# Reworked prologue, half-by-half residual product, direct bias load and split last output block in a raw-semaphore conditioned RNN kernel

A Trainium2 kernel in raw Bass, reviewed for correctness before it was run.

## The reference

~~~python
import numpy as np
import jax
import jax.numpy as jnp
def _softmax(x, axis=-1):
    return jax.nn.softmax(x, axis=axis)
def _gelu(x):
    return jax.nn.gelu(x, approximate=True)
def _silu(x):
    return jax.nn.silu(x)
def _sigmoid(x):
    return jax.nn.sigmoid(x)
def _layernorm(x, axis=-1, eps=1e-05):
    m = jnp.mean(x, axis=axis, keepdims=True)
    v = jnp.var(x, axis=axis, keepdims=True)
    return (x - m) / jnp.sqrt(v + eps)
def _scatter_add(tgt, idx, src, axis=0):
    return tgt.at[idx].add(src)
def _segment_sum(src, seg, n):
    return jax.ops.segment_sum(src, seg, n)
kernel_name = 'mk_cond_resid_d2_seqx_r4_fd4b69'
def setup_inputs(seed: int=0):
    np.random.seed(seed)
    _w = jnp.asarray
    def _rec_inputs():
        import jax
        import jax.numpy as jnp
        _rk = jax.random.key(seed)
        x = -0.000125 + 0.9999 * jax.random.normal(jax.random.fold_in(_rk, 1), (4, 512, 256), jnp.float32)
        _lenS = 512 - jax.random.randint(jax.random.fold_in(_rk, 7), (4,), 0, max(1, 512 // 4) + 1, jnp.int32)
        _lenS2 = 512 - jax.random.randint(jax.random.fold_in(_rk, 8), (4,), 0, max(1, 512 // 4) + 1, jnp.int32)
        cond_1024 = 0.00513981 + 1.0024 * jax.random.normal(jax.random.fold_in(_rk, 11), (4, 256), jnp.float32)
        return (x, cond_1024)
    x, cond_1024 = _rec_inputs()
    def _L0_cond_setup():
        import jax, jax.numpy as jnp
        import numpy as np
        IN_FEATURES = 256
        OUT_FEATURES = 256
        BATCH = 32
        SEQ = 256
        EPS = 1e-08
        key = jax.random.key(seed)
        k1, k2, k3 = jax.random.split(key, 3)
        Efou = jax.random.normal(k1, (BATCH, SEQ, IN_FEATURES), dtype=jnp.float32)
        y = jax.random.normal(k2, (BATCH, IN_FEATURES), dtype=jnp.float32)
        weight = jax.random.normal(k3, (IN_FEATURES, OUT_FEATURES), dtype=jnp.float32)
        return {'Efou': Efou, 'y': y, 'weight': weight}
    _L0_cond_all = _L0_cond_setup()
    _L0_cond_in = {k: v for k, v in _L0_cond_all.items() if k in ('weight',)}
    del _L0_cond_all
    def _L1_cond_setup():
        import jax, jax.numpy as jnp
        import numpy as np
        N, T, D, H = (128, 128, 256, 256)
        key = jax.random.key(seed)
        k1, k2, k3, k4 = jax.random.split(key, 4)
        x = jax.random.normal(k1, (N, T, D), dtype=jnp.float32)
        h0 = jax.random.normal(k2, (N, H), dtype=jnp.float32)
        Wx = jax.random.normal(k3, (D, H), dtype=jnp.float32) / np.sqrt(D)
        Wh = jax.random.normal(k4, (H, H), dtype=jnp.float32) / np.sqrt(H)
        b = jnp.zeros((H,), dtype=jnp.float32)
        return {'x': x, 'h0': h0, 'Wx': Wx, 'Wh': Wh, 'b': b}
    _L1_cond_all = _L1_cond_setup()
    _L1_cond_in = {k: v for k, v in _L1_cond_all.items() if k in ('Wx', 'Wh', 'b')}
    del _L1_cond_all
    return {'x': x, 'cond_1024': cond_1024, 'L0_cond_weight': _L0_cond_in['weight'], 'L1_cond_Wx': _L1_cond_in['Wx'], 'L1_cond_Wh': _L1_cond_in['Wh'], 'L1_cond_b': _L1_cond_in['b']}
def reference(x, cond_1024, L0_cond_weight, L1_cond_Wx, L1_cond_Wh, L1_cond_b):
    import jax
    import jax.numpy as jnp
    def _L0_cond_ref(Efou, y, weight):
        import jax, jax.numpy as jnp
        import numpy as np
        IN_FEATURES = 256
        OUT_FEATURES = 256
        BATCH = 32
        SEQ = 256
        EPS = 1e-08
        scale = 1.0 / np.sqrt(np.float32(weight.shape[0]))
        ys = y * scale
        d = jax.lax.rsqrt(jnp.einsum('bi,io->bo', ys * ys, weight * weight) + EPS)
        out = jnp.einsum('bsi,io->bso', Efou * ys[:, None, :], weight) * d[:, None, :]
        return out
    def _L1_cond_ref(x, h0, Wx, Wh, b):
        import jax, jax.numpy as jnp
        import numpy as np
        N, T, D, H = (128, 128, 256, 256)
        xp = jnp.einsum('ntd,dh->nth', x, Wx) + b
        def step(prev_h, xp_t):
            next_h = jnp.tanh(xp_t + prev_h @ Wh)
            return (next_h, next_h)
        _, hs = jax.lax.scan(step, h0, jnp.swapaxes(xp, 0, 1))
        return jnp.swapaxes(hs, 0, 1)
    x = x + _L0_cond_ref(x, cond_1024, L0_cond_weight)
    x = x + _L1_cond_ref(x, cond_1024, L1_cond_Wx, L1_cond_Wh, L1_cond_b)
    return x
_drawn_inputs = setup_inputs
def setup_inputs(seed=0):
    import zlib
    import numpy as np
    out = dict(_drawn_inputs(seed))
    spreads = {'L1_cond_b': (0.0, 0.1)}
    factors = {}
    for name, (base, spread) in spreads.items():
        noise = np.random.default_rng([zlib.crc32(name.encode()), seed]).standard_normal(out[name].shape)
        drawn = base * np.exp(spread * noise) if base else spread * noise
        out[name] = jnp.asarray(drawn.astype(out[name].dtype))
    for name, factor in factors.items():
        out[name] = (out[name] * factor).astype(out[name].dtype)
    return out
~~~

## The kernel before

This version passed the check below.

~~~python
from contextlib import ExitStack
import concourse.bass as bass
from concourse import mybir
F32 = mybir.dt.float32
BF16 = mybir.dt.bfloat16
ALU = mybir.AluOpType
ACT = mybir.ActivationFunctionType
P = 128
Q = 32
QUADS = P // Q
BANK = 512
EPS = 1e-8
DMA = 16
WINDOW = 7
FILL_EVEN, FILL_ODD, FILL_PIECE, FILL_TRANSPOSES = 640,352,32,96
X_TRANSPOSE = 0
X_COPY = 1
LINEAR = (4, 6, 8, 10)
OUT_TRANSPOSE = 14
OUT_COPY, OUT_FREE = 15, 30
INPUT = (16, 18, 20, 22)
SEED_TAIL = (1, 2)
SEED_HEAD = (27, 28)
def build_cond_residual_rnn(nc, x, cond, w0, wx, wh, bias, out):
    B, T, D = x.shape
    HALVES = D // P
    L = P // B
    BLOCKS = T // L
    HL = L // 2
    PAD = (WINDOW - 1) * B
    SLOTS = L // 2
    assert HALVES == 2 and D == HALVES * P and T == BLOCKS * L and L % 4 == 0 and BLOCKS >= 4
    assert SEED_HEAD[0] // 2 + 1 - (WINDOW - 1) >= SLOTS // 2
    ctx = ExitStack()
    with ctx:
        def sb(name, shape, dtype=F32):
            return ctx.enter_context(nc.sbuf_tensor(name, shape, dtype))
        def bank(name):
            return ctx.enter_context(nc.psum_tensor(name, [P, BANK], F32))
        def sem(name):
            return ctx.enter_context(nc.semaphore(name))
        w0_sb = sb("w0_sb", [P, HALVES, D])
        wx_sb = sb("wx_sb", [P, HALVES, D])
        wh_sb = sb("wh_sb", [P, HALVES, D])
        w0_sq = sb("w0_sq", [P, HALVES, D])
        bias_rows = sb("bias_rows", [HALVES, P])
        bias_t = sb("bias_t", [P, HALVES])
        ident = sb("ident", [P, P])
        zeros = sb("zeros", [P, BANK], BF16)
        cond_rows = sb("cond_rows", [B, D])
        ys = sb("ys", [P, HALVES, B])
        ys_sq = sb("ys_sq", [P, HALVES, B])
        energy = sb("energy", [P, HALVES, B])
        minus_half = sb("minus_half", [P, HALVES, B])
        demod = sb("demod", [P, HALVES, B])
        tanh_probe = sb("tanh_probe", [1, 1])
        x_rows = sb("x_rows", [P, 2, D])
        x_t = sb("x_t", [P, HALVES, B, L])
        xs_t = sb("xs_t", [P, HALVES, B, L])
        lin_t = sb("lin_t", [P, HALVES, B, L])
        x2_next = sb("x2_next", [P, HALVES, B, L])
        x2_now = sb("x2_now", [P, HALVES, B, L])
        h_t = sb("h_t", [P, HALVES, PAD + L * B])
        sum_t = sb("sum_t", [P, HALVES, B, L])
        out_rows = sb("out_rows", [P, D])
        z = [[bank(f"z{half}_{parity}") for parity in ("even", "odd")] for half in range(HALVES)]
        rows_ps = bank("rows_ps")
        lin_ps = bank("lin_ps")
        input_ps = bank("input_ps")
        idle_ps = bank("idle_ps")
        xt_ps, out_ps = rows_ps[:, 0:D], rows_ps[:, D:2 * D]
        cond_ps = lin_ps[:, 0:HALVES * B]
        bias_ps = lin_ps[:, HALVES * B:HALVES * (B + 1)]
        energy_ps = input_ps[:, 0:HALVES * B]
        cond_loaded = sem("cond_loaded")
        w0_loaded = sem("w0_loaded")
        wx_loaded = sem("wx_loaded")
        wh_loaded = sem("wh_loaded")
        bias_loaded = sem("bias_loaded")
        x_first_loaded = sem("x_first_loaded")
        x_loaded = sem("x_loaded")
        zeros_set = sem("zeros_set")
        h_padded = sem("h_padded")
        ident_zeroed = sem("ident_zeroed")
        ident_ready = sem("ident_ready")
        minus_half_set = sem("minus_half_set")
        tanh_loaded = sem("tanh_loaded")
        cond_transposed = sem("cond_transposed")
        bias_ready = sem("bias_ready")
        ys_ready = sem("ys_ready")
        ys_sq_ready = sem("ys_sq_ready")
        w0_sq_ready = sem("w0_sq_ready")
        energy_summed = sem("energy_summed")
        energy_ready = sem("energy_ready")
        demod_ready = sem("demod_ready")
        z_opened = sem("z_opened")
        z_ready = [sem("z0_ready"), sem("z1_ready")]
        h_ready = [sem("h0_ready"), sem("h1_ready")]
        z_seeded = sem("z_seeded")
        x_transposed = sem("x_transposed")
        x_t_ready = sem("x_t_ready")
        xs_ready = sem("xs_ready")
        lin_summed = sem("lin_summed")
        lin_ready = sem("lin_ready")
        x2_ready = sem("x2_ready")
        x2_kept = sem("x2_kept")
        input_summed = sem("input_summed")
        sum_ready = sem("sum_ready")
        out_transposed = sem("out_transposed")
        out_rows_ready = sem("out_rows_ready")
        out_stored = sem("out_stored")
        assert X_TRANSPOSE < LINEAR[0] and LINEAR[-1] < OUT_TRANSPOSE < INPUT[0] and INPUT[-1] < SEED_HEAD[0]
        def blocks(engine, block):
            block(0, True, False)
            with nc.Fori(1, BLOCKS - 1, engines=(engine.engine,), hint_back_edge=True) as i:
                block(i, False, False)
            block(BLOCKS - 1, False, True)
        def token_rows(dram, t0):
            return dram[:, bass.ds(t0, L), :]
        def split_rows(w):
            return w.rearrange("(k p) n -> p k n", p=P)
        block_ctx = ctx.enter_context(nc.Block())
        @block_ctx.sync
        def _(sp):
            sp.dma_start(cond_rows[:], cond).then_inc(cond_loaded, DMA)
            sp.dma_start(x_rows[:, 1, :], token_rows(x, 0)).then_inc(x_first_loaded, DMA)
            sp.dma_start(bias_rows[:], bias.rearrange("(h p) -> h p", p=P)).then_inc(bias_loaded, DMA)
            sp.dma_start(x_rows[:, 0, :], token_rows(x, L)).then_inc(x_loaded, DMA)
            def load(i):
                sp.wait_ge(x_transposed, i + 2)
                sp.dma_start(x_rows[:, 0, :], token_rows(x, (i + 2) * L)).then_inc(x_loaded, DMA)
            def store(i):
                sp.wait_ge(out_rows_ready, i + 1)
                sp.dma_start(token_rows(out, i * L), out_rows[:]).then_inc(out_stored, DMA)
            load(0)
            with sp.Fori(1, BLOCKS - 2) as i:
                load(i)
                store(i - 1)
            for i in range(BLOCKS - 3, BLOCKS):
                store(i)
            sp.wait_ge(out_stored, DMA * BLOCKS)
        @block_ctx.gpsimd
        def _(pool):
            nc.gpsimd.memset(ident[:], 0.0).then_inc(ident_zeroed, 1)
            nc.gpsimd.memset(minus_half[:], -0.5).then_inc(minus_half_set, 1)
            pool.wait_ge(ident_zeroed, 1)
            nc.gpsimd.affine_select(out=ident[:], in_=ident[:], compare_op=ALU.not_equal, fill=1.0,
                                    base=0, pattern=[[-1, P]], channel_multiplier=1).then_inc(ident_ready, 1)
            nc.gpsimd.memset(h_t[:, :, 0:PAD], 0.0).then_inc(h_padded, 1)
            nc.gpsimd.memset(h_t[:, :, (L - 1) * B:PAD + (L - 1) * B], 0.0).then_inc(h_padded, 1)
            pool.dma_start(wh_sb[:], split_rows(wh)).then_inc(wh_loaded, DMA)
            pool.wait_ge(minus_half_set, 1)
            pool.wait_ge(energy_ready, 1)
            nc.gpsimd.tensor_tensor(demod[:], energy[:], minus_half[:], ALU.pow).then_inc(demod_ready, 1)
        @block_ctx.tensor
        def _(pe):
            def stream_zeros(columns):
                while columns > 0:
                    n = min(columns, BANK)
                    nc.tensor.matmul(idle_ps[0:Q, 0:n], zeros[:, 0:Q], zeros[:, 0:n], start=True, stop=True,
                                     tile_position=(0, 0))
                    columns -= n
            def transpose_x(slot):
                for k in range(HALVES):
                    last = nc.tensor.transpose(xt_ps[:, k * P:(k + 1) * P], x_rows[:, slot, k * P:(k + 1) * P],
                                               ident[:])
                last.then_inc(x_transposed, 1)
            def transpose_out():
                for half in range(HALVES):
                    last = nc.tensor.transpose(out_ps[:, half * P:(half + 1) * P],
                                               sum_t[:, half].rearrange("p b t -> p (b t)"), ident[:])
                last.then_inc(out_transposed, 1)
            def by_tiles(dst, weights, half, moving, **flags):
                for q in range(QUADS):
                    at = half * P + Q * q
                    last = nc.tensor.matmul(dst[Q * q:Q * (q + 1), :], weights[:, at:at + Q], moving,
                                            tile_position=(0, Q * q), **flags)
                return last
            PIECES = [(half, k) for half in range(HALVES) for k in range(HALVES)]
            def piece_of_product(dst, weights, tokens, half, k):
                return by_tiles(dst[:, half * P:(half + 1) * P], weights[:, k], half,
                                tokens[:, k].rearrange("p b t -> p (b t)"), start=(k == 0), stop=(k == HALVES - 1))
            def whole_product(dst, weights, tokens):
                for half in range(HALVES):
                    for k in range(HALVES):
                        last = nc.tensor.matmul(dst[:, half * P:(half + 1) * P], weights[:, k, half * P:(half + 1) * P],
                                                tokens[:, k].rearrange("p b t -> p (b t)"),
                                                start=(k == 0), stop=(k == HALVES - 1))
                return last
            pe.wait_ge(zeros_set, 1)
            for half in range(HALVES):
                for parity in range(2):
                    for q in range(QUADS):
                        last = nc.tensor.matmul(z[half][parity][Q * q:Q * (q + 1), 0:PAD + SLOTS * B], zeros[:, 0:Q],
                                                zeros[:, 0:PAD + SLOTS * B], start=True, stop=True,
                                                tile_position=(0, Q * q))
            last.then_inc(z_opened, 1)
            stream_zeros(1280)
            pe.wait_ge(ident_ready, 1)
            pe.wait_ge(cond_loaded, DMA)
            for k in range(HALVES):
                last = nc.tensor.transpose(cond_ps[:, k * B:(k + 1) * B], cond_rows[:, k * P:(k + 1) * P],
                                           ident[0:B, 0:B])
            last.then_inc(cond_transposed, 1)
            stream_zeros(1408)
            pe.wait_ge(x_first_loaded, DMA)
            transpose_x(1)
            stream_zeros(0)
            pe.wait_ge(ys_sq_ready, 1)
            pe.wait_ge(w0_sq_ready, 1)
            for half in range(HALVES):
                for k in range(HALVES):
                    last = by_tiles(energy_ps[:, half * B:(half + 1) * B], w0_sq[:, k], half, ys_sq[:, k],
                                    start=(k == 0), stop=(k == HALVES - 1))
            last.then_inc(energy_summed, 1)
            pe.wait_ge(bias_loaded, DMA)
            nc.tensor.transpose(bias_ps, bias_rows[:], ident[0:HALVES, 0:HALVES]).then_inc(cond_transposed, 1)
            stream_zeros(128)
            pe.wait_ge(bias_ready, 1)
            pe.wait_ge(xs_ready, 1)
            whole_product(lin_ps, w0_sb, xs_t).then_inc(lin_summed, 1)
            stream_zeros(3072)
            pe.wait_ge(wx_loaded, DMA)
            pe.wait_ge(x2_ready, 1)
            whole_product(input_ps, wx_sb, x2_next).then_inc(input_summed, 1)
            pe.wait_ge(wh_loaded, DMA)
            pe.wait_ge(h_padded, 2)
            stream_zeros(1024)
            ORDERS = ([(0, 0), (0, 1), (1, 0), (1, 1)], [(0, 0), (1, 0), (0, 1), (1, 1)])
            def block(i, first, last_block):
                for s in range(L):
                    if first and s < 2:
                        pe.wait_ge(z_seeded, s + 1)
                    if s in (SEED_TAIL[0] + 1, SEED_TAIL[1] + 1):
                        pe.wait_ge(z_seeded, 4 * i + 3 + SEED_TAIL.index(s - 1))
                    if not last_block and s in (SEED_HEAD[0] + 1, SEED_HEAD[1] + 1):
                        pe.wait_ge(z_seeded, 4 * i + 5 + SEED_HEAD.index(s - 1))
                    h_end = PAD + B * ((s - 1) % L + 1)
                    z_end = PAD + B * (s // 2 + 1)
                    waited = set()
                    for k, half in ORDERS[s % 2]:
                        if k not in waited:
                            pe.wait_ge(h_ready[k], i * L + s + 1)
                            waited.add(k)
                        last = by_tiles(z[half][s % 2][:, z_end - WINDOW * B:z_end], wh_sb[:, k], half,
                                        h_t[:, k, h_end - WINDOW * B:h_end], start=False, stop=True,
                                        skip_group_check=True)
                        if k == HALVES - 1:
                            last.then_inc(z_ready[half], 1)
                    if last_block and s == L - 1:
                        continue
                    fill = FILL_EVEN if s % 2 == 0 else FILL_ODD
                    if not last_block:
                        if s == X_TRANSPOSE:
                            pe.wait_ge(x_loaded, DMA * (i + 1))
                            transpose_x(0)
                            fill = FILL_TRANSPOSES
                        if s == LINEAR[0]:
                            pe.wait_ge(xs_ready, i + 2)
                        if s == INPUT[0]:
                            pe.wait_ge(x2_ready, i + 2)
                        if s in LINEAR:
                            last = piece_of_product(lin_ps, w0_sb, xs_t, *PIECES[LINEAR.index(s)])
                            fill = FILL_PIECE
                        if s in INPUT:
                            last = piece_of_product(input_ps, wx_sb, x2_next, *PIECES[INPUT.index(s)])
                            fill = FILL_PIECE
                        if s == LINEAR[-1]:
                            last.then_inc(lin_summed, 1)
                        if s == INPUT[-1]:
                            last.then_inc(input_summed, 1)
                    if not first and s == OUT_TRANSPOSE:
                        pe.wait_ge(sum_ready, 2 * i)
                        transpose_out()
                        fill = FILL_TRANSPOSES
                    stream_zeros(fill)
            blocks(pe, block)
            pe.wait_ge(sum_ready, 2 * BLOCKS)
            transpose_out()
        @block_ctx.vector
        def _(dve):
            def cut(tile, lo, hi):
                return tile[:].rearrange("p h b t -> p (h b) t")[:, :, lo:hi]
            def per_column(tile):
                return tile[:].rearrange("p h (b o) -> p (h b) o", o=1).broadcast_to([P, HALVES * B, L])
            def scale_x(n):
                dve.wait_ge(x_t_ready, n)
                nc.vector.tensor_tensor(cut(xs_t, 0, L), cut(x_t, 0, L), per_column(ys), ALU.mult)\
                    .then_inc(xs_ready, 1)
            def make_x2(n):
                dve.wait_ge(lin_summed, n)
                product = lin_ps[:, 0:D].rearrange("p (c t) -> p c t", t=L)
                nc.vector.tensor_tensor(cut(lin_t, 0, L), product, per_column(demod), ALU.mult).then_inc(lin_ready, 1)
                dve.wait_ge(lin_ready, n)
                nc.vector.tensor_tensor(cut(x2_next, 0, L), cut(lin_t, 0, L), cut(x_t, 0, L), ALU.add)\
                    .then_inc(x2_ready, 1)
            def keep_x2(lo, hi):
                nc.vector.tensor_copy(cut(x2_now, lo, hi), cut(x2_next, lo, hi)).then_inc(x2_kept, 1)
            def add_out(lo, hi):
                for half in range(HALVES):
                    h = h_t[:, half, PAD + B * lo:PAD + B * hi].rearrange("p (t b) -> p b t", b=B)
                    last = nc.vector.tensor_tensor(sum_t[:, half, :, lo:hi], x2_now[:, half, :, lo:hi], h, ALU.add)
                last.then_inc(sum_ready, 1)
            def seed(parity, lo, hi):
                for half in range(HALVES):
                    src = input_ps[:, half * P:(half + 1) * P].rearrange("p (b u v) -> p v u b", b=B, v=2)
                    dst = z[half][parity][:, PAD + B * lo // 2:PAD + B * hi // 2].rearrange("p (u b) -> p u b", b=B)
                    last = nc.vector.tensor_scalar(dst, src[:, parity, lo // 2:hi // 2], bias_t[:, half:half + 1],
                                                   None, ALU.add)
                last.then_inc(z_seeded, 1)
            def states_written(count):
                for ready in h_ready:
                    dve.wait_ge(ready, count)
            nc.vector.memset(zeros[:], 0.0).then_inc(zeros_set, 1)
            dve.wait_ge(cond_transposed, 1)
            nc.vector.tensor_scalar(ys[:].rearrange("p h b -> p (h b)"), cond_ps, float(D) ** -0.5,
                                    None, ALU.mult).then_inc(ys_ready, 1)
            dve.wait_ge(ys_ready, 1)
            nc.vector.tensor_tensor(ys_sq[:], ys[:], ys[:], ALU.mult).then_inc(ys_sq_ready, 1)
            for half in range(HALVES):
                nc.vector.tensor_copy(h_t[:, half, PAD + B * (L - 1):PAD + B * L],
                                      cond_ps[:, half * B:(half + 1) * B]).then_inc(h_ready[half], 1)
            dve.wait_ge(w0_loaded, DMA)
            nc.vector.tensor_tensor(w0_sq[:], w0_sb[:], w0_sb[:], ALU.mult).then_inc(w0_sq_ready, 1)
            scale_x(1)
            dve.wait_ge(energy_summed, 1)
            nc.vector.tensor_scalar(energy[:].rearrange("p h b -> p (h b)"), energy_ps, EPS, None,
                                    ALU.add).then_inc(energy_ready, 1)
            dve.wait_ge(cond_transposed, 2)
            nc.vector.tensor_copy(bias_t[:], bias_ps).then_inc(bias_ready, 1)
            dve.wait_ge(demod_ready, 1)
            make_x2(1)
            dve.wait_ge(x2_ready, 1)
            keep_x2(0, HL)
            keep_x2(HL, L)
            dve.wait_ge(z_opened, 1)
            dve.wait_ge(input_summed, 1)
            dve.wait_ge(bias_ready, 1)
            for parity in range(2):
                seed(parity, 0, HL)
            def block(i, first, last_block):
                if not first:
                    states_written(i * L + 1)
                    dve.wait_ge(x2_kept, 2 * i + 1)
                    add_out(HL, L)
                for parity, s in enumerate(SEED_TAIL):
                    states_written(i * L + s + 1)
                    seed(parity, HL, L)
                if not first:
                    dve.wait_ge(sum_ready, 2 * i)
                    keep_x2(HL, L)
                if not last_block:
                    scale_x(i + 2)
                    dve.wait_ge(x2_kept, 2 * i + 2)
                    make_x2(i + 2)
                states_written(i * L + HL + 1)
                if not first:
                    dve.wait_ge(out_transposed, i)
                add_out(0, HL)
                if not last_block:
                    dve.wait_ge(x2_ready, i + 2)
                    dve.wait_ge(sum_ready, 2 * i + 1)
                    keep_x2(0, HL)
                    dve.wait_ge(input_summed, i + 2)
                    for parity, s in enumerate(SEED_HEAD):
                        states_written(i * L + s + 1)
                        seed(parity, 0, HL)
            blocks(dve, block)
            states_written(T + 1)
            dve.wait_ge(x2_kept, 2 * BLOCKS)
            add_out(HL, L)
        @block_ctx.scalar
        def _(act):
            act.dma_start(w0_sb[:], split_rows(w0)).then_inc(w0_loaded, DMA)
            act.dma_start(wx_sb[:], split_rows(wx)).then_inc(wx_loaded, DMA)
            act.wait_ge(minus_half_set, 1)
            nc.scalar.activation(tanh_probe[:], minus_half[0:1, 0, 0:1], ACT.Tanh).then_inc(tanh_loaded, 1)
            def copy_x(n):
                act.wait_ge(x_transposed, n)
                nc.scalar.copy(x_t[:].rearrange("p h b t -> p (h b t)"), xt_ps).then_inc(x_t_ready, 1)
            def copy_out(n):
                act.wait_ge(out_transposed, n)
                nc.scalar.copy(out_rows[:], out_ps).then_inc(out_rows_ready, 1)
            copy_x(1)
            def block(i, first, last_block):
                for s in range(L):
                    h_at, z_at = PAD + B * s, PAD + B * (s // 2)
                    for half in range(HALVES):
                        act.wait_ge(z_ready[half], i * L + s + 1)
                        nc.scalar.activation(h_t[:, half, h_at:h_at + B], z[half][s % 2][:, z_at:z_at + B],
                                             ACT.Tanh).then_inc(h_ready[half], 1)
                    if not last_block and s == X_COPY:
                        copy_x(i + 2)
                    if not first and s == OUT_COPY:
                        copy_out(i)
                    if not first and s == OUT_FREE:
                        act.wait_ge(out_stored, DMA * i)
            blocks(act, block)
            copy_out(BLOCKS)
_INS = ["x", "cond_1024", "L0_cond_weight", "L1_cond_Wx", "L1_cond_Wh", "L1_cond_b"]
_OUTS = [((4, 512, 256), "float32")]
def kernel(**inputs):
    import numpy as _np
    import concourse.bacc as _bacc
    from concourse import mybir as _mybir
    from concourse.bass_utils import run_bass_kernel_spmd as _run
    nc = _bacc.Bacc("TRN2", target_bir_lowering=False, num_devices=1)
    arrays, args = {}, []
    for name in _INS:
        a = _np.ascontiguousarray(inputs[name])
        arrays[f"in_{name}_dram"] = a
        args.append(nc.dram_tensor(f"in_{name}_dram", a.shape, _mybir.dt.from_np(a.dtype), kind="ExternalInput").ap())
    for i, (shape, dtype) in enumerate(_OUTS):
        dt = _mybir.dt.from_np(_np.dtype(dtype))
        args.append(nc.dram_tensor(f"out_{i}_dram", shape, dt, kind="ExternalOutput").ap())
    build_cond_residual_rnn(nc, *args)
    r = _run(nc, [arrays], core_ids=[0])
    return r.results[0]["out_0_dram"]
~~~

## The change

The change shortens the start and end of the kernel and retunes the filler matmuls. The bias is loaded by DMA straight into its per-partition layout, so its PE transpose and PSUM copy go away. The second residual input is produced one feature half at a time, so the first input product can begin before both halves are ready. The last output block is also split by half, through two PSUM banks and two evacuating engines, and stored once both halves have landed.

~~~diff
--- before.py
+++ after.py
@@ -11,9 +11,9 @@
 BANK = 512
 EPS = 1e-8
 DMA = 16
 WINDOW = 7
-FILL_EVEN, FILL_ODD, FILL_PIECE, FILL_TRANSPOSES = 640,352,32,96
+FILL_EVEN, FILL_ODD, FILL_TRANSPOSES = 672, 352, 96
 X_TRANSPOSE = 0
 X_COPY = 1
 LINEAR = (4, 6, 8, 10)
 OUT_TRANSPOSE = 14
@@ -42,9 +42,8 @@
         w0_sb = sb("w0_sb", [P, HALVES, D])
         wx_sb = sb("wx_sb", [P, HALVES, D])
         wh_sb = sb("wh_sb", [P, HALVES, D])
         w0_sq = sb("w0_sq", [P, HALVES, D])
-        bias_rows = sb("bias_rows", [HALVES, P])
         bias_t = sb("bias_t", [P, HALVES])
         ident = sb("ident", [P, P])
         zeros = sb("zeros", [P, BANK], BF16)
         cond_rows = sb("cond_rows", [B, D])
@@ -68,10 +67,10 @@
         lin_ps = bank("lin_ps")
         input_ps = bank("input_ps")
         idle_ps = bank("idle_ps")
         xt_ps, out_ps = rows_ps[:, 0:D], rows_ps[:, D:2 * D]
+        last_ps = [out_ps, lin_ps]
         cond_ps = lin_ps[:, 0:HALVES * B]
-        bias_ps = lin_ps[:, HALVES * B:HALVES * (B + 1)]
         energy_ps = input_ps[:, 0:HALVES * B]
         cond_loaded = sem("cond_loaded")
         w0_loaded = sem("w0_loaded")
         wx_loaded = sem("wx_loaded")
@@ -85,9 +84,8 @@
         ident_ready = sem("ident_ready")
         minus_half_set = sem("minus_half_set")
         tanh_loaded = sem("tanh_loaded")
         cond_transposed = sem("cond_transposed")
-        bias_ready = sem("bias_ready")
         ys_ready = sem("ys_ready")
         ys_sq_ready = sem("ys_sq_ready")
         w0_sq_ready = sem("w0_sq_ready")
         energy_summed = sem("energy_summed")
@@ -123,9 +121,9 @@
         @block_ctx.sync
         def _(sp):
             sp.dma_start(cond_rows[:], cond).then_inc(cond_loaded, DMA)
             sp.dma_start(x_rows[:, 1, :], token_rows(x, 0)).then_inc(x_first_loaded, DMA)
-            sp.dma_start(bias_rows[:], bias.rearrange("(h p) -> h p", p=P)).then_inc(bias_loaded, DMA)
+            sp.dma_start(bias_t[:], bias.rearrange("(h p) -> p h", p=P), allow_slow_non_contiguous=True).then_inc(bias_loaded, DMA)
             sp.dma_start(x_rows[:, 0, :], token_rows(x, L)).then_inc(x_loaded, DMA)
             def load(i):
                 sp.wait_ge(x_transposed, i + 2)
                 sp.dma_start(x_rows[:, 0, :], token_rows(x, (i + 2) * L)).then_inc(x_loaded, DMA)
@@ -135,10 +133,12 @@
             load(0)
             with sp.Fori(1, BLOCKS - 2) as i:
                 load(i)
                 store(i - 1)
-            for i in range(BLOCKS - 3, BLOCKS):
-                store(i)
+            store(BLOCKS - 3)
+            store(BLOCKS - 2)
+            sp.wait_ge(out_rows_ready, BLOCKS + 1)
+            sp.dma_start(token_rows(out, (BLOCKS - 1) * L), out_rows[:]).then_inc(out_stored, DMA)
             sp.wait_ge(out_stored, DMA * BLOCKS)
         @block_ctx.gpsimd
         def _(pool):
             nc.gpsimd.memset(ident[:], 0.0).then_inc(ident_zeroed, 1)
@@ -164,12 +164,14 @@
                 for k in range(HALVES):
                     last = nc.tensor.transpose(xt_ps[:, k * P:(k + 1) * P], x_rows[:, slot, k * P:(k + 1) * P],
                                                ident[:])
                 last.then_inc(x_transposed, 1)
+            def transpose_half(dst, half):
+                return nc.tensor.transpose(dst[:, half * P:(half + 1) * P],
+                                           sum_t[:, half].rearrange("p b t -> p (b t)"), ident[:])
             def transpose_out():
                 for half in range(HALVES):
-                    last = nc.tensor.transpose(out_ps[:, half * P:(half + 1) * P],
-                                               sum_t[:, half].rearrange("p b t -> p (b t)"), ident[:])
+                    last = transpose_half(out_ps, half)
                 last.then_inc(out_transposed, 1)
             def by_tiles(dst, weights, half, moving, **flags):
                 for q in range(QUADS):
                     at = half * P + Q * q
@@ -179,15 +181,12 @@
             PIECES = [(half, k) for half in range(HALVES) for k in range(HALVES)]
             def piece_of_product(dst, weights, tokens, half, k):
                 return by_tiles(dst[:, half * P:(half + 1) * P], weights[:, k], half,
                                 tokens[:, k].rearrange("p b t -> p (b t)"), start=(k == 0), stop=(k == HALVES - 1))
-            def whole_product(dst, weights, tokens):
-                for half in range(HALVES):
-                    for k in range(HALVES):
-                        last = nc.tensor.matmul(dst[:, half * P:(half + 1) * P], weights[:, k, half * P:(half + 1) * P],
-                                                tokens[:, k].rearrange("p b t -> p (b t)"),
-                                                start=(k == 0), stop=(k == HALVES - 1))
-                return last
+            def whole_array_piece(dst, weights, tokens, half, k):
+                return nc.tensor.matmul(dst[:, half * P:(half + 1) * P], weights[:, k, half * P:(half + 1) * P],
+                                        tokens[:, k].rearrange("p b t -> p (b t)"),
+                                        start=(k == 0), stop=(k == HALVES - 1))
             pe.wait_ge(zeros_set, 1)
             for half in range(HALVES):
                 for parity in range(2):
                     for q in range(QUADS):
@@ -204,26 +203,26 @@
             last.then_inc(cond_transposed, 1)
             stream_zeros(1408)
             pe.wait_ge(x_first_loaded, DMA)
             transpose_x(1)
-            stream_zeros(0)
             pe.wait_ge(ys_sq_ready, 1)
             pe.wait_ge(w0_sq_ready, 1)
             for half in range(HALVES):
                 for k in range(HALVES):
                     last = by_tiles(energy_ps[:, half * B:(half + 1) * B], w0_sq[:, k], half, ys_sq[:, k],
                                     start=(k == 0), stop=(k == HALVES - 1))
             last.then_inc(energy_summed, 1)
-            pe.wait_ge(bias_loaded, DMA)
-            nc.tensor.transpose(bias_ps, bias_rows[:], ident[0:HALVES, 0:HALVES]).then_inc(cond_transposed, 1)
-            stream_zeros(128)
-            pe.wait_ge(bias_ready, 1)
             pe.wait_ge(xs_ready, 1)
-            whole_product(lin_ps, w0_sb, xs_t).then_inc(lin_summed, 1)
-            stream_zeros(3072)
+            for half, k in PIECES:
+                last = whole_array_piece(lin_ps, w0_sb, xs_t, half, k)
+            last.then_inc(lin_summed, 1)
+            stream_zeros(1536)
             pe.wait_ge(wx_loaded, DMA)
-            pe.wait_ge(x2_ready, 1)
-            whole_product(input_ps, wx_sb, x2_next).then_inc(input_summed, 1)
+            for half, k in PIECES:
+                if half == 0:
+                    pe.wait_ge(x2_ready, k + 1)
+                last = whole_array_piece(input_ps, wx_sb, x2_next, half, k)
+            last.then_inc(input_summed, 1)
             pe.wait_ge(wh_loaded, DMA)
             pe.wait_ge(h_padded, 2)
             stream_zeros(1024)
             ORDERS = ([(0, 0), (0, 1), (1, 0), (1, 1)], [(0, 0), (1, 0), (0, 1), (1, 1)])
@@ -257,15 +256,15 @@
                             fill = FILL_TRANSPOSES
                         if s == LINEAR[0]:
                             pe.wait_ge(xs_ready, i + 2)
                         if s == INPUT[0]:
-                            pe.wait_ge(x2_ready, i + 2)
+                            pe.wait_ge(x2_ready, 2 * (i + 2))
                         if s in LINEAR:
                             last = piece_of_product(lin_ps, w0_sb, xs_t, *PIECES[LINEAR.index(s)])
-                            fill = FILL_PIECE
+                            fill = 0
                         if s in INPUT:
                             last = piece_of_product(input_ps, wx_sb, x2_next, *PIECES[INPUT.index(s)])
-                            fill = FILL_PIECE
+                            fill = 0
                         if s == LINEAR[-1]:
                             last.then_inc(lin_summed, 1)
                         if s == INPUT[-1]:
                             last.then_inc(input_summed, 1)
@@ -274,10 +273,11 @@
                         transpose_out()
                         fill = FILL_TRANSPOSES
                     stream_zeros(fill)
             blocks(pe, block)
-            pe.wait_ge(sum_ready, 2 * BLOCKS)
-            transpose_out()
+            for half in range(HALVES):
+                pe.wait_ge(sum_ready, 2 * BLOCKS + half)
+                transpose_half(last_ps[half], half).then_inc(out_transposed, 1)
         @block_ctx.vector
         def _(dve):
             def cut(tile, lo, hi):
                 return tile[:].rearrange("p h b t -> p (h b) t")[:, :, lo:hi]
@@ -288,19 +288,24 @@
                 nc.vector.tensor_tensor(cut(xs_t, 0, L), cut(x_t, 0, L), per_column(ys), ALU.mult)\
                     .then_inc(xs_ready, 1)
             def make_x2(n):
                 dve.wait_ge(lin_summed, n)
-                product = lin_ps[:, 0:D].rearrange("p (c t) -> p c t", t=L)
-                nc.vector.tensor_tensor(cut(lin_t, 0, L), product, per_column(demod), ALU.mult).then_inc(lin_ready, 1)
-                dve.wait_ge(lin_ready, n)
-                nc.vector.tensor_tensor(cut(x2_next, 0, L), cut(lin_t, 0, L), cut(x_t, 0, L), ALU.add)\
-                    .then_inc(x2_ready, 1)
+                for half in range(HALVES):
+                    product = lin_ps[:, half * P:(half + 1) * P].rearrange("p (b t) -> p b t", t=L)
+                    scale = demod[:, half].rearrange("p (b o) -> p b o", o=1).broadcast_to([P, B, L])
+                    nc.vector.tensor_tensor(lin_t[:, half], product, scale, ALU.mult).then_inc(lin_ready, 1)
+                for half in range(HALVES):
+                    dve.wait_ge(lin_ready, 2 * n - 1 + half)
+                    nc.vector.tensor_tensor(x2_next[:, half], lin_t[:, half], x_t[:, half], ALU.add)\
+                        .then_inc(x2_ready, 1)
             def keep_x2(lo, hi):
                 nc.vector.tensor_copy(cut(x2_now, lo, hi), cut(x2_next, lo, hi)).then_inc(x2_kept, 1)
+            def add_half(half, lo, hi):
+                h = h_t[:, half, PAD + B * lo:PAD + B * hi].rearrange("p (t b) -> p b t", b=B)
+                return nc.vector.tensor_tensor(sum_t[:, half, :, lo:hi], x2_now[:, half, :, lo:hi], h, ALU.add)
             def add_out(lo, hi):
                 for half in range(HALVES):
-                    h = h_t[:, half, PAD + B * lo:PAD + B * hi].rearrange("p (t b) -> p b t", b=B)
-                    last = nc.vector.tensor_tensor(sum_t[:, half, :, lo:hi], x2_now[:, half, :, lo:hi], h, ALU.add)
+                    last = add_half(half, lo, hi)
                 last.then_inc(sum_ready, 1)
             def seed(parity, lo, hi):
                 for half in range(HALVES):
                     src = input_ps[:, half * P:(half + 1) * P].rearrange("p (b u v) -> p v u b", b=B, v=2)
@@ -325,18 +330,16 @@
             scale_x(1)
             dve.wait_ge(energy_summed, 1)
             nc.vector.tensor_scalar(energy[:].rearrange("p h b -> p (h b)"), energy_ps, EPS, None,
                                     ALU.add).then_inc(energy_ready, 1)
-            dve.wait_ge(cond_transposed, 2)
-            nc.vector.tensor_copy(bias_t[:], bias_ps).then_inc(bias_ready, 1)
             dve.wait_ge(demod_ready, 1)
             make_x2(1)
-            dve.wait_ge(x2_ready, 1)
+            dve.wait_ge(x2_ready, 2)
             keep_x2(0, HL)
             keep_x2(HL, L)
             dve.wait_ge(z_opened, 1)
             dve.wait_ge(input_summed, 1)
-            dve.wait_ge(bias_ready, 1)
+            dve.wait_ge(bias_loaded, DMA)
             for parity in range(2):
                 seed(parity, 0, HL)
             def block(i, first, last_block):
                 if not first:
@@ -357,19 +360,22 @@
                 if not first:
                     dve.wait_ge(out_transposed, i)
                 add_out(0, HL)
                 if not last_block:
-                    dve.wait_ge(x2_ready, i + 2)
+                    dve.wait_ge(x2_ready, 2 * (i + 2))
                     dve.wait_ge(sum_ready, 2 * i + 1)
                     keep_x2(0, HL)
                     dve.wait_ge(input_summed, i + 2)
                     for parity, s in enumerate(SEED_HEAD):
                         states_written(i * L + s + 1)
                         seed(parity, 0, HL)
             blocks(dve, block)
-            states_written(T + 1)
             dve.wait_ge(x2_kept, 2 * BLOCKS)
-            add_out(HL, L)
+            for half in range(HALVES):
+                dve.wait_ge(h_ready[half], T + 1)
+                add_half(half, HL, L).then_inc(sum_ready, 1)
+            dve.wait_ge(out_transposed, BLOCKS)
+            nc.vector.tensor_copy(out_rows[:, 0:P], last_ps[0][:, 0:P]).then_inc(out_rows_ready, 1)
         @block_ctx.scalar
         def _(act):
             act.dma_start(w0_sb[:], split_rows(w0)).then_inc(w0_loaded, DMA)
             act.dma_start(wx_sb[:], split_rows(wx)).then_inc(wx_loaded, DMA)
@@ -395,9 +401,10 @@
                         copy_out(i)
                     if not first and s == OUT_FREE:
                         act.wait_ge(out_stored, DMA * i)
             blocks(act, block)
-            copy_out(BLOCKS)
+            act.wait_ge(out_transposed, BLOCKS + 1)
+            nc.scalar.copy(out_rows[:, P:D], last_ps[1][:, P:D]).then_inc(out_rows_ready, 1)
 _INS = ["x", "cond_1024", "L0_cond_weight", "L1_cond_Wx", "L1_cond_Wh", "L1_cond_b"]
 _OUTS = [((4, 512, 256), "float32")]
 def kernel(**inputs):
     import numpy as _np
~~~

## The check

The check is the build for the chip, then a run in the instruction-level simulator with its race detector on. The run must end, and the outputs must be finite and agree with the reference within bounds. The ways it can end:

A. it passes
B. a data race: two accesses to the same memory (SBUF, PSUM or DRAM) that nothing orders, a PSUM bank conflict among them
C. a semaphore race: a wait that different increments can meet, or an increment or clear that is not ordered with a wait and can change what the wait sees
D. deadlock or hang: instructions wait on each other for ever, whether the build finds the cycle, the simulator stops, or the run times out
E. NaN or inf turns up in an output or on the way
F. wrong values: finite, but they differ from the reference by more than the check allows
G. a read of memory that was never written or still holds another tile's data, or an access out of bounds
H. the build refuses the kernel: no space, an operand or instruction that the hardware rules do not allow, or a check of the builder such as low-precision accumulation
I. the chip stops the program with an error

## The review, before the run

Constants: B=4, L=32, BLOCKS=16, HL=16, T=512.

**`out_rows_ready`: two incrementing engines (least trusted).**
- ACT's `copy_out(i)` runs in blocks 1 to 15 and gives 15. The tail adds one from DVE and one from ACT, for 17.
- SP waits 14, then 15, then `BLOCKS + 1` = 17. The two tail increments are unordered with each other, but no wait asks for 16, and 17 needs both.
- DVE's increment cannot stand in for ACT's 15th. DVE first waits `h_ready[half], T + 1`, which ACT signals after `copy_out(15)`.
- It also comes after SP's wait for 15. `store(14)` must raise `out_stored` to 240 before ACT passes `OUT_FREE` in block 15 and runs step 31.

**`out_rows` reuse.** ACT waits `out_stored, DMA * i` with i=15 at s=30. The step-31 tanh results follow, and DVE waits for them before the tail, so its write to columns 0:128 is ordered after `store(14)`'s read. ACT's write to 128:256 follows its own wait.

**`out_transposed`.** Blocks 1 to 15 give 15; the tail halves give 16 and 17. DVE waits 16 and ACT waits 17; PE alone increments it.

**Tail PSUM banks.**
- Half 0 goes to `rows_ps[:, 256:384]`, read by DVE. Half 1 goes to `lin_ps[:, 128:256]`, read by ACT.
- The banks differ, so the PE write of half 1 cannot collide with DVE's read of half 0. The PSUM page makes that the collision condition.
- The last earlier read of `lin_ps` is `make_x2(16)` in block 14. The last earlier read of `out_ps` is `copy_out(15)`, which precedes `h_ready` 513.

**`sum_ready`.** Block 0 gives 1 and each later block gives 2, totalling 31. The tail gives 32 and 33, matching `2 * BLOCKS + half`. PE reads `sum_t[:, 0]` while DVE writes `sum_t[:, 1]`; these are disjoint. Block 15's `out_transposed` wait protects `sum_t` from the previous transposes.

**`lin_ready` and `x2_ready`.**
- Each call of `make_x2(n)` now adds 2 to both. The waits `2 * n - 1 + half` give 2n-1 and 2n.
- The prologue PE waits 1 before k=0 and 2 before k=1 of half 0. Half 1 needs no further wait.
- In the loop, PE and DVE both wait `2 * (i + 2)`, the full count after call i+2. The prologue `keep_x2` waits 2. No old single-count wait remains.

**Buffers behind them.**
- `lin_t` is rewritten only after DVE waited for the previous full `x2_ready`.
- `x2_next` is rewritten after `x2_kept, 2 * i + 2` and the previous block's `input_summed`.
- `x_t` is overwritten by `copy_x` only after PE saw the full `x2_ready`, through `input_summed`, seeds and `z_ready`.

**`lin_ps` and `input_ps` in the prologue.** `cond_ps` is last read by the `h_t` copies. Both precede `w0_sq_ready` and `xs_ready` on DVE, and PE waits for these before the linear product. `energy_ps` is read before DVE can raise `x2_ready`, so the input product cannot overwrite it early. The old `bias_ready` wait protected only the removed `bias_ps`.

**Bias.** `"(h p) -> p h"` gives `bias_t[p, h] = bias[h*128+p]`, the layout the transpose produced. DVE waits `bias_loaded, DMA` before its first `seed`. The innermost source step is 128 elements, so this becomes 256 tiny descriptors. The DMA page treats that as slow rather than illegal, far under 65,535 per engine. Acceptance rests on `allow_slow_non_contiguous=True` being a builder argument.

**Shapes.** `product`, `scale`, `lin_t[:, half]` and `x_t[:, half]` are all [128, 4, 32]. `demod[:, half]` broadcasts over time as before.

**Fillers.** `fill = 0` emits nothing and 672 splits into 512+160. They write only `idle_ps`, which nobody reads. z hazards rest on `h_ready`, `z_ready` and `z_seeded`, not delay.

**Deadlock.** The prologue chain is transpose, x copy, `scale_x`, linear, `make_x2`, input product, seeds. It has no back edge. The tail runs ACT, DVE add, PE, DVE/ACT copy, SP.

**Numerics.** The arithmetic and accumulation order are unchanged.

Chances: A 86%, B 3%, C 4%, D 1%, E 0.5%, F 1%, G 0.5%, H 4%, I 0%.
Forecast: A.

## The result

The version passed the check.

## An earlier try

An earlier version of this change gave wrong values:

~~~text
output 0 (4, 512, 256): relative error 1.083e-01 (under 2e-2 is asked for); farthest at (1, 13, 25): -3.3276257514953613 for 1.0819156169891357
~~~

From that version to this one:

~~~diff
--- before.py
+++ after.py
@@ -12,7 +12,7 @@
 EPS = 1e-8
 DMA = 16
 WINDOW = 7
-FILL_EVEN, FILL_ODD, FILL_PIECE, FILL_TRANSPOSES = 640,352,32,96
+FILL_EVEN, FILL_ODD, FILL_TRANSPOSES = 672, 352, 96
 X_TRANSPOSE = 0
 X_COPY = 1
 LINEAR = (4, 6, 8, 10)
@@ -106,7 +106,6 @@
         sum_ready = sem("sum_ready")
         out_transposed = sem("out_transposed")
         out_rows_ready = sem("out_rows_ready")
-        last_half_ready = sem("last_half_ready")
         out_stored = sem("out_stored")
         assert X_TRANSPOSE < LINEAR[0] and LINEAR[-1] < OUT_TRANSPOSE < INPUT[0] and INPUT[-1] < SEED_HEAD[0]
         def blocks(engine, block):
@@ -116,8 +115,6 @@
             block(BLOCKS - 1, False, True)
         def token_rows(dram, t0):
             return dram[:, bass.ds(t0, L), :]
-        def last_rows(dram, lo, hi):
-            return dram[:, T - L:T, lo:hi]
         def split_rows(w):
             return w.rearrange("(k p) n -> p k n", p=P)
         block_ctx = ctx.enter_context(nc.Block())
@@ -139,9 +136,9 @@
                 store(i - 1)
             store(BLOCKS - 3)
             store(BLOCKS - 2)
-            sp.wait_ge(out_rows_ready, BLOCKS)
-            sp.dma_start(last_rows(out, 0, P), out_rows[:, 0:P]).then_inc(out_stored, DMA)
-            sp.wait_ge(out_stored, DMA * (BLOCKS + 1))
+            sp.wait_ge(out_rows_ready, BLOCKS + 1)
+            sp.dma_start(token_rows(out, (BLOCKS - 1) * L), out_rows[:]).then_inc(out_stored, DMA)
+            sp.wait_ge(out_stored, DMA * BLOCKS)
         @block_ctx.gpsimd
         def _(pool):
             nc.gpsimd.memset(ident[:], 0.0).then_inc(ident_zeroed, 1)
@@ -185,12 +182,10 @@
             def piece_of_product(dst, weights, tokens, half, k):
                 return by_tiles(dst[:, half * P:(half + 1) * P], weights[:, k], half,
                                 tokens[:, k].rearrange("p b t -> p (b t)"), start=(k == 0), stop=(k == HALVES - 1))
-            def half_products(dst, weights, tokens, k):
-                for half in range(HALVES):
-                    last = nc.tensor.matmul(dst[:, half * P:(half + 1) * P], weights[:, k, half * P:(half + 1) * P],
-                                            tokens[:, k].rearrange("p b t -> p (b t)"),
-                                            start=(k == 0), stop=(k == HALVES - 1), skip_group_check=True)
-                return last
+            def whole_array_piece(dst, weights, tokens, half, k):
+                return nc.tensor.matmul(dst[:, half * P:(half + 1) * P], weights[:, k, half * P:(half + 1) * P],
+                                        tokens[:, k].rearrange("p b t -> p (b t)"),
+                                        start=(k == 0), stop=(k == HALVES - 1))
             pe.wait_ge(zeros_set, 1)
             for half in range(HALVES):
                 for parity in range(2):
@@ -209,7 +204,6 @@
             stream_zeros(1408)
             pe.wait_ge(x_first_loaded, DMA)
             transpose_x(1)
-            stream_zeros(0)
             pe.wait_ge(ys_sq_ready, 1)
             pe.wait_ge(w0_sq_ready, 1)
             for half in range(HALVES):
@@ -217,20 +211,20 @@
                     last = by_tiles(energy_ps[:, half * B:(half + 1) * B], w0_sq[:, k], half, ys_sq[:, k],
                                     start=(k == 0), stop=(k == HALVES - 1))
             last.then_inc(energy_summed, 1)
-            stream_zeros(0)
             pe.wait_ge(xs_ready, 1)
-            for k in range(HALVES):
-                last = half_products(lin_ps, w0_sb, xs_t, k)
+            for half, k in PIECES:
+                last = whole_array_piece(lin_ps, w0_sb, xs_t, half, k)
             last.then_inc(lin_summed, 1)
             stream_zeros(1536)
             pe.wait_ge(wx_loaded, DMA)
-            for k in range(HALVES):
-                pe.wait_ge(x2_ready, k + 1)
-                last = half_products(input_ps, wx_sb, x2_next, k)
+            for half, k in PIECES:
+                if half == 0:
+                    pe.wait_ge(x2_ready, k + 1)
+                last = whole_array_piece(input_ps, wx_sb, x2_next, half, k)
             last.then_inc(input_summed, 1)
             pe.wait_ge(wh_loaded, DMA)
             pe.wait_ge(h_padded, 2)
-            stream_zeros(512)
+            stream_zeros(1024)
             ORDERS = ([(0, 0), (0, 1), (1, 0), (1, 1)], [(0, 0), (1, 0), (0, 1), (1, 1)])
             def block(i, first, last_block):
                 for s in range(L):
@@ -266,10 +260,10 @@
                             pe.wait_ge(x2_ready, 2 * (i + 2))
                         if s in LINEAR:
                             last = piece_of_product(lin_ps, w0_sb, xs_t, *PIECES[LINEAR.index(s)])
-                            fill = FILL_PIECE
+                            fill = 0
                         if s in INPUT:
                             last = piece_of_product(input_ps, wx_sb, x2_next, *PIECES[INPUT.index(s)])
-                            fill = FILL_PIECE
+                            fill = 0
                         if s == LINEAR[-1]:
                             last.then_inc(lin_summed, 1)
                         if s == INPUT[-1]:
@@ -409,9 +403,7 @@
                         act.wait_ge(out_stored, DMA * i)
             blocks(act, block)
             act.wait_ge(out_transposed, BLOCKS + 1)
-            nc.scalar.copy(out_rows[:, P:D], last_ps[1][:, P:D]).then_inc(last_half_ready, 1)
-            act.wait_ge(last_half_ready, 1)
-            act.dma_start(last_rows(out, P, D), out_rows[:, P:D]).then_inc(out_stored, DMA)
+            nc.scalar.copy(out_rows[:, P:D], last_ps[1][:, P:D]).then_inc(out_rows_ready, 1)
 _INS = ["x", "cond_1024", "L0_cond_weight", "L1_cond_Wx", "L1_cond_Wh", "L1_cond_b"]
 _OUTS = [((4, 512, 256), "float32")]
 def kernel(**inputs):
~~~

## Why

The prologue products depend most on matmul order. `lin_ps` and `input_ps` each hold both output halves in one bank, in columns 0:128 and 128:256, and every `k == 0` matmul starts its group. The new loops run `for half, k in PIECES`, which is (0,0), (0,1), (1,0), (1,1). Half 0 has received both terms before half 1 starts.

The Trainium skill's page "PSUM — Partial Sum Buffer" says a starting matmul clears the written-bits of the whole bank over its quadrants, while data stay. Half 1's start therefore costs half 0 nothing, because no later matmul adds to half 0.

The earlier try used `half_products`, with `k` outside and `half` inside: (0,0), (1,0), (0,1), (1,1). Half 1's start cleared half 0's bits, so half 0's `k == 1` matmul overwrote instead of adding. Half 0 lost its `k == 0` term in both prologue products, for output features 0 to 127 of the first 32 steps. Half 1 kept both terms within each product.

The reported worst element, (1, 13, 25), lies at step 13 and feature 25, inside that region. That try also passed `skip_group_check=True`, which the passing version drops for these matmuls. What that check would have said is not shown.

The partial wait for `x2_next` also holds. PE waits `x2_ready, k + 1` only when `half == 0`, so it has waited for both parts before (1,0) and (1,1). In the loop each `make_x2` adds 2, and PE and DVE wait `2 * (i + 2)`. Had PE kept `i + 2`, in block 0 it would wait for 2, a count the prologue already reached, and could read `x2_next` before `make_x2(2)` wrote it (not run).

In the tail, `last_ps = [out_ps, lin_ps]` puts the transposes in two banks. PE can write half 1 while DVE copies half 0, since the wait just before that copy is `out_transposed, BLOCKS` and half 1 gives the next count. With both halves in `out_ps`, that write could meet DVE's read in one bank (not run). `lin_ps` is free by then: its last reader before the tail is `make_x2(16)`, called in block 14.

The last store waits `out_rows_ready, BLOCKS + 1`. ACT's `copy_out` gives 15, and the two tail copies give 16 and 17. DVE reaches its copy only after `h_ready[half], T + 1`, which ACT signals after `copy_out(15)`, so DVE cannot supply the 15th increment. A wait for `BLOCKS` on this semaphore could be met by one tail copy while the other half was unwritten (not run).

For the final sums, block 0 gives one `sum_ready` and each of 15 later blocks two, 31 in all. The tail makes 32 and 33, matching `2 * BLOCKS + half`.

The bias arrives as `bias_t[p, h] = bias[h*128+p]`, and DVE waits `bias_loaded, DMA` before its first `seed`. The build accepted the strided load.

The evidence does not isolate the repair. The same diff also changed the last store, the semaphore for the second half and the filler counts. The loss in `half_products` follows from the flag rule and fits the worst element, but no run reverses the order alone.

## On a chip

No chip run is shown. In the code the orderings examined rest on semaphores and on each engine's own program order, not on the filler matmuls, but whether the new filler counts and the strided bias load pay off in time on a chip rests on nothing shown.

## The review in hindsight

The forecast was right. Its steps on the tail counts hold: "no wait asks for 16, and 17 needs both", together with the separate banks for the two tail transposes and the doubled `x2_ready` waits.

One step was right but left without a reason. The place where the earlier try most likely broke got a single unargued line: "The arithmetic and accumulation order are unchanged." The line is true, since `PIECES` has the same order as the removed `whole_product`, but the review never listed that order or followed the start flags through the shared bank. It placed least trust in `out_rows_ready` instead. Writing out (0,0), (0,1), (1,0), (1,1) against `start=(k == 0)` would have given that line its reason.

## What to carry to other kernels

When a matmul loop is reordered so that work can start earlier, list the matmuls per PSUM bank with their start flags, and check that no group starts while another in the same bank and quadrants still has terms to add. On trn2 such a slip gives wrong numbers and no error. Let the position of the worst element guide the search: here the step and the feature together pointed to the prologue and to half 0.
